# A change to a kernel

A Trainium2 kernel in raw Bass. Each change is traced through the code before it is run; then its result is given, and at the end why.

## The inputs

The reference program's inputs, by name, type and shape:

~~~text
L0_attn_x: float32 [8, 512, 128]
L0_attn_Wq: float32 [128, 128]
L0_attn_bq: float32 [128]
L0_attn_Wk: float32 [128, 128]
L0_attn_bk: float32 [128]
L0_attn_Wv: float32 [128, 128]
L0_attn_bv: float32 [128]
L0_attn_Wo: float32 [128, 128]
L0_attn_bo: float32 [128]
L0_ffn_conv_w: float32 [128, 128, 3]
L0_ffn_conv_b: float32 [128]
L0_ffn_wqkv: float32 [384, 128]
L0_ffn_bqkv: float32 [384]
L0_ffn_wo: float32 [128, 128]
L0_ffn_bo: float32 [128]
L0_ffn_ln1_g: float32 [128]
L0_ffn_ln1_b: float32 [128]
L0_ffn_gate_w: float32 [128, 8]
L0_ffn_gate_b: float32 [8]
L0_ffn_w1: float32 [8, 128, 512]
L0_ffn_b1: float32 [8, 512]
L0_ffn_w2: float32 [8, 512, 128]
L0_ffn_b2: float32 [8, 128]
L0_ffn_ln2_g: float32 [128]
L0_ffn_ln2_b: float32 [128]
~~~

## The kernel

This version passes the check below. Parts that the changes do not touch are left out, as marked.

~~~python
from contextlib import ExitStack
import numpy as np
import concourse.bass as bass
from concourse import mybir
ALU = mybir.AluOpType
ACT = mybir.ActivationFunctionType
AX = mybir.AxisListType
F32 = mybir.dt.float32
F32R = mybir.dt.float32r
BF16 = mybir.dt.bfloat16
B, S, D = 8, 512, 128
H, DH = 16, 8
E, FF = 8, 512
TC = S // 128
FC = FF // 128
G, HG = 4, 4
# ... lines 17 to 25 left out
TICKS = 64
P2_AT = 24
PV_LAG = 5
EXPERTS_AT = 112
DOWN_LAG = 6
# ... lines 31 to 36 left out
    def count(self, per_unit, k):
        return per_unit * self.n + k
def wait(eng, sem, value):
    if isinstance(value, int) and value <= 0:
        return
    eng.wait_ge(sem, value)
def macaron(nc, x, Wq, bq, Wk, bk, Wv, bv, Wo, bo, conv_w, conv_b, wqkv, bqkv, wo, bo2, ln1_g, ln1_b,
            gate_w, gate_b, w1, b1, w2, b2, ln2_g, ln2_b, out):
    with ExitStack() as ctx:
# ... lines 46 to 54 left out
        hid_ps = psum("hid_ps")
        y_ps = psum("y_ps")
        misc = psum("misc")
        w1h, w1l = sb("w1h", [128, E * FF], F32R), sb("w1l", [128, E * FF], F32R)
# ... lines 59 to 91 left out
        x1h, x1l = sb("x1h", [128, S], F32R), sb("x1l", [128, S], F32R)
# ... lines 93 to 116 left out
        dram = [nc.dram_tensor(f"{n}_dram", [3, H, DH, S], BF16).ap() for n in ("q_parts", "k_parts")]
# ... lines 118 to 120 left out
        for n in """
# ... lines 122 to 128 left out
            c_cT c_cTs c_x1 c_x1p c_xn c_xnT c_x1h c_x1f c_x1l gate_out gate_in
            c_gate f_in e_in e_stored m_in m_in2 m_stored c_lg c_gmax c_lg2 c_eg c_gsum c_ginv c_pr c_prT c_prTs
            h_mm h_hi h_full h_lo h_lo_last y_mm y_gated y_acc
            e_T e_t e_zn e_zg e_zb e_x
            m_xn m_xT m_xh m_xl m_q m_mq m_k m_qk m_s m_max m_sc m_ex m_sum m_inv m_wt m_w m_v m_o m_out m_t
            m_x
        """.split():
            assert n not in s, n
            s[n] = sem(n)
        def col(k):
            return cols[:, k:k + 1]
        def chunk(ap, c):
            return ap[:, c * 128:(c + 1) * 128]
        def rows_of(dram, b):
            at = dram[b:b + 1] if isinstance(b, int) else dram[bass.ds(b, 1)]
            return at.rearrange("a (c p) d -> p (a c) d", p=128)
        def chunks(tile):
            return tile[:].rearrange("p (c d) -> p c d", c=TC)
        s["ld_w"] = [sem(f"ld_w{k}") for k in range(GATE_RING)]
        LAST_UNIT = UNITS - 1
# ... lines 149 to 160 stand in the diff
            if back == "mid":
                return MID_FIRST <= i0 < MID_FIRST + B
            return 0 <= i0 - back <= LAST_UNIT
        def wait_misc(pe, tick, i, i0):
            before = [(t, b, n, per, k, 0) for t, b, n, per, k in misc_uses if t < tick]
            earlier = [(t, b, n, per, k, 1) for t, b, n, per, k in misc_uses]
            for t, b, n, per, k, ago in reversed(earlier + before):
                if in_iteration(i0 - ago, b):
                    u = i - ago - (MID_FIRST if b == "mid" else b)
                    name = "a_r1" if n == "a_m3r" else n
                    wait(pe, s[name], per * u + k)
                    return
        def run(eng, iteration):
            for i in (-1, 0, 1):
                iteration(i, i % 2, i)
            for a, b in ((2, MID_FIRST), (MID_FIRST, MID_FIRST + B)):
                with eng.Fori(a, b, 2) as r:
# ... lines 178 to 181 left out
        def walk(i, parity, i0, unit_tick, mid_tick=None):
            for t in range(TICKS):
                if mid_tick and in_iteration(i0, "mid"):
                    mid_tick(t, Unit(i - MID_FIRST, parity), i, i0)
                for back in (2, 1, 0, -1):
                    if in_iteration(i0, back):
                        unit_tick(t + TICKS * back, Unit(i - back, (parity - back) % 2), t, i, i0)
        def staged(k):
            return gate_b128[:, k % GATE_RING, :], s["ld_w"][k % GATE_RING], 16 * (k // GATE_RING + 1)
        def split_of(k):
            if k < E:
                return [w[:, k * FF:(k + 1) * FF] for w in (w1h, w1l)]
            return [w[:, (k - E) * FC:(k - E + 1) * FC, :].rearrange("p f d -> p (f d)") for w in (w2h, w2l)]
        def is_last(T, t, i0):
            return i0 - (T - t) // TICKS == LAST_UNIT
# ... lines 197 to 201 left out
        SPLIT_EVERY = TICKS // (2 * E)
        NM_AT = {17 + 16 * g: g for g in range(G)}
# ... lines 204 to 207 left out
        def _(sp):
            def load(dst, src, name):
                sp.dma_start(dst, src).then_inc(s[name], 16)
# ... lines 211 to 216 left out
            load(vec_rows[V_CONV:V_CONV + 1, :], row(conv_b), "ld_vec")
            load(vec_rows[V_BQ:V_BQ + 2, :], bqkv[0:2 * D].rearrange("(a n) -> a n", a=2), "ld_vec")
            for k, v in ((V_G1, ln1_g), (V_B1, ln1_b), (V_MBQ, bq), (V_MBK, bk), (V_MBV, bv))[0:5]:
                load(vec_rows[k:k + 1, :], row(v), "ld_vec")
            load(vec_rows[V_B2:V_B2 + E, :], b2, "ld_vec")
            load(wqkv_raw, wqkv.rearrange("(j o) i -> o j i", j=3), "ld_qkv")
            load(wo_raw, wo, "ld_wo")
            for k, v in enumerate((Wq, Wk, Wv)):
                load(mws[:, k, :], v, "ld_mid")
            for dst, v in ((bv_b, bqkv[2 * D:3 * D]), (bo_b, bo2), (g2_b, ln2_g),
                           (b2_b, ln2_b), (mbo_b, bo)):
                load(dst[:], v.partition_broadcast(128), "ld_bc")
            load(gb_b[:], gate_b.partition_broadcast(128), "ld_bc")
            load(mwo[:], Wo, "ld_small")
            load(gws[:], gate_w, "ld_small")
            load(stream[B // 2:], x[B // 2:], "ld_x")
            def wait_sp(sem, value):
# ... lines 234 to 240 stand in the diff
                        sp.dma_start(dram[k].rearrange("a h d q -> (h d) a q"), parts[k][:]).then_inc(s["parts_out"], 16)
                if T in LOADS_AT:
                    g = LOADS_AT[T]
                    wait_sp(s["parts_out"], u.count(32, 32))
                    wait_sp(s["a_s2"], (u.n - 1) * 64 + 16 * g + 16)
                    wait_sp(s["pack_zero"], 2)
                    wait_sp(s["pack_in"], u.count(192 * G, 192 * g))
                    hs = slice(g * HG, (g + 1) * HG)
                    for k, packed in ((0, Qp), (1, Kp)):
                        for row, part in enumerate(PART_OF_ROW[k]):
# ... lines 251 to 258 stand in the diff
                        sp.dma_start(Qp[MAX_ROW + part:MAX_ROW + part + 1, g * HG:(g + 1) * HG, :],
                                     m_parts[:, part, :]).then_inc(s["a_m_in"], 16)
                if T == 119:
                    wait_sp(s["c_prTs"], u.count(1, 1))
                    wait_sp(s["gate_in"], u.count(32, 0))
                    sp.dma_start(gate_dram, gateT[:]).then_inc(s["gate_out"], 16)
                for half, at in ((0, 120), (1, 151)):
                    if T == at:
                        es = slice(half * GATE_RING, (half + 1) * GATE_RING)
                        wait_sp(s["gate_out"], u.count(16, 16))
                        wait_sp(s["y_gated"], u.count(8, half * GATE_RING))
                        if i0 < 2:
                            sp.wait_ge(s["set_wl"], 2 * E)
                        wait_sp(s["gate_in"], u.count(32, 16 * half))
                        sp.dma_start(gate_b128[:], gate_dram[es].partition_broadcast(128))\
                            .then_inc(s["gate_in"], 16)
                if T == 18 - TICKS and i0 >= 0:
# ... lines 276 to 281 left out
                        sp.dma_start(chunks(f_xn), rows_of(stream, u.n % B)).then_inc(s["f_in"], 16)
                if T == 180:
                    wait_sp(s["e_stored"], u.count(16, 0))
                    if i0 > MID_FIRST:
                        wait_sp(s["m_stored"], ended_mids(i, i0) * 16 + 16)
                    src = rows_of(x, u.n % B) if i0 < MID_FIRST else rows_of(stream, u.n % B)
                    sp.dma_start(chunks(resid), src).then_inc(s["e_in"], 16)
                if T == 191:
                    wait_sp(s["e_x"], u.count(1, 1))
                    sp.dma_start(rows_of(out, u.n % B), chunks(resid)).then_inc(s["e_stored"], 16)
            def ended_mids(i, i0):
                return i - MID_FIRST + 1 if i0 < MID_FIRST + B else B
            def mid(t, b, i, i0):
                if t == 0:
                    wait_sp(s["e_stored"], (b.n + 1) * 16)
                    wait_sp(s["m_out"], b.count(1, 0))
                    sp.dma_start(chunks(m_xn), rows_of(out, b.n % B)).then_inc(s["m_in"], 16)
# ... lines 299 to 305 stand in the diff
            run(sp, lambda i, p, i0: walk(i, p, i0, tick, mid))
            sp.wait_ge(s["e_stored"], 16 * UNITS)
        @block.gpsimd
        def _(pool):
            pool.memset(ident[:], 0.0).then_inc(s["ident0"], 1)
            pool.wait_ge(s["ident0"], 1)
            pool.affine_select(out=ident[:], in_=ident[:], compare_op=ALU.not_equal, fill=1.0, base=0,
                               pattern=[[-1, 128]], channel_multiplier=1).then_inc(s["ident_ready"], 1)
            pool.memset(Qp[:].bitcast(F32), 0.0).then_inc(s["pack_zero"], 1)
            pool.memset(minus_half[:], -0.5).then_inc(s["heads0"], 1)
            pool.memset(eps_t[:], EPS).then_inc(s["heads0"], 1)
            pool.memset(heads8[:], 1.0).then_inc(s["heads0"], 1)
            pool.wait_ge(s["heads0"], 3)
            blocks = heads8[:].rearrange("p (h d) -> p h d", d=DH)
            pool.affine_select(out=blocks, in_=blocks, compare_op=ALU.is_ge, fill=0.0, base=0,
                               pattern=[[-DH, H], [0, DH]], channel_multiplier=1).then_inc(s["heads1"], 1)
            pool.wait_ge(s["heads1"], 1)
            pool.affine_select(out=blocks, in_=blocks, compare_op=ALU.is_ge, fill=0.0, base=DH - 1,
                               pattern=[[DH, H], [0, DH]], channel_multiplier=-1).then_inc(s["heads_ready"], 1)
            def load_expert(k):
                src = w1[k] if k < E else w2[k - E].rearrange("(f p) d -> p f d", p=128)
                dst, loaded, _ = staged(k)
                if k >= E:
                    dst = dst.rearrange("p (f d) -> p f d", f=FC)
                if k >= GATE_RING:
                    pool.wait_ge(s["set_wl"], k + 1 - GATE_RING)
                pool.dma_start(dst, src).then_inc(loaded, 16)
# ... lines 333 to 336 left out
                wait(pool, s[f"{key}_mv"], n + 1)
                pool.tensor_tensor(ve[:], mv[:, :, 1], eps_t[:], ALU.add).then_inc(s[f"{key}_ve"], 1)
                wait(pool, s[f"{key}_ve"], n + 1)
                pool.tensor_tensor(ve[:], ve[:], minus_half[:], ALU.pow).then_inc(s[f"{key}_rs"], 1)
            def per_chunk(v):
                return v[:].unsqueeze(1).to_broadcast([128, TC, D])
            def tick(T, u, t, i, i0):
                if i0 == 0 and T == t and t % SPLIT_EVERY == 0:
                    k = t // SPLIT_EVERY
                    high, low = split_of(k)
                    pool.wait_ge(s["set_wh"], k + 1)
                    pool.tensor_tensor(low, staged(k)[0], high.bitcast(F32), ALU.subtract).then_inc(s["set_wl"], 1)
                if i0 == 0 and T == t and t % SPLIT_EVERY == 1 and t // SPLIT_EVERY + GATE_RING < 2 * E:
                    load_expert(t // SPLIT_EVERY + GATE_RING)
                if T == 22 - TICKS:
                    inv_std("f", u.n)
                    if i0 < 0:
# ... lines 354 to 360 stand in the diff
                    n = m // 2
                    wait(pool, s["h_hi"], u.count(32, n + 1))
# ... lines 363 to 369 stand in the diff
                    wait(pool, s["y_acc"], u.count(8, e))
                    ya = yacc[u.parity]
                    pool.tensor_tensor(ya[:], ya[:], gated[:], ALU.add).then_inc(s["y_acc"], 1)
                if T == 185:
                    inv_std("e", u.n)
                if T == 187:
                    wait(pool, s["e_zn"], u.count(1, 1))
                    wait(pool, s["g2_half"], 2)
                    pool.tensor_tensor(zn[:].rearrange("p (c d) -> p c d", c=TC),
                                       zn[:].rearrange("p (c d) -> p c d", c=TC), per_chunk(g2_b), ALU.mult)\
                        .then_inc(s["e_zg"], 1)
                    wait(pool, s["e_zg"], u.count(1, 1))
                    pool.tensor_tensor(zn[:].rearrange("p (c d) -> p c d", c=TC),
                                       zn[:].rearrange("p (c d) -> p c d", c=TC), per_chunk(b2_b), ALU.add)\
                        .then_inc(s["e_zb"], 1)
            def mid(t, b, i, i0):
                if t == 4:
                    inv_std("m", b.n)
            run(pool, lambda i, p, i0: walk(i, p, i0, tick, mid))
        @block.scalar
        def _(act):
# ... lines 391 to 398 left out
            def tick(T, u, t, i, i0):
# ... lines 400 to 404 left out
                if T == 26 - TICKS:
                    wait(act, s["f_xT"], u.count(1, 1))
                    wait(act, s["f_conv"], u.count(1, 0))
                    if in_iteration(i0, "mid"):
                        wait(act, s["m_v"], i - MID_FIRST + 1)
                    wait(act, s["zero_v"], 1)
                    act.activation(xh[:, 1:S + 1], misc[:], ACT.Copy).then_inc(s["f_xh"], 1)
                    if i0 < 0:
                        set_up()
                if T == 36 - TICKS:
                    wait(act, s["f_conv"], u.count(1, 1))
                    wait(act, s["f_qk"], u.count(2, 0))
                    act.activation(ch[:], misc[:], ACT.Identity, bias=col(V_CONV)).then_inc(s["f_ch"], 1)
                    wait(act, s["c_x1"], u.n - 1)
                    act.activation(conv[u.parity][:], misc[:], ACT.Identity, bias=col(V_CONV))\
                        .then_inc(s["f_c"], 1)
                for k, at, bias in ((0, 38 - TICKS, V_BQ), (1, 41 - TICKS, V_BK)):
                    if T == at:
                        wait(act, s["f_qk"], u.count(2, k + 1))
# ... lines 424 to 430 stand in the diff
                            act.wait_ge(s["ld_mid"], 48)
                            act.activation(mwh[:], mws, ACT.Copy).then_inc(s["set_mh"], 1)
                if T in NM_AT:
                    g = NM_AT[T]
# ... lines 435 to 442 stand in the diff
                    n, j = divmod(T - P2_AT, HG)
                    wait(act, s["a_s2"], u.count(64, T - P2_AT + 1))
                    wait(act, s["a_pv"], u.count(16, n - 1))
                    act.activation(probs[:, n % 2, j, :], score2[(T - P2_AT) % 2][:], ACT.Exp, scale=SCALE)\
                        .then_inc(s["a_exp"], 1)
                if T - 42 in (0, 16, 32, 48):
                    g = (T - 42) // 16
                    wait(act, s["a_pv"], u.count(16, 4 * g + 4))
                    wait(act, s["a_ctxT"], u.count(4, g))
                    wait(act, s["c_x1"], u.n)
                    act.activation(ctxT[:], ctx_ps[:], ACT.Copy).then_inc(s["a_ctx"], 1)
                if T == 95:
# ... lines 455 to 461 stand in the diff
                if T == 115:
                    wait(act, s["c_lg2"], u.count(1, 1))
                    act.activation(eg[:], lg2[:], ACT.Exp).then_inc(s["c_eg"], 1)
                if T == 118:
                    wait(act, s["c_prT"], u.count(1, 1))
                    wait(act, s["gate_out"], u.count(16, 0))
                    act.activation(gateT[:], misc[0:E, :], ACT.Copy).then_inc(s["c_prTs"], 1)
                m = T - EXPERTS_AT
                if 0 <= m < 64 and m % 2 == 0:
                    n = m // 2
                    wait(act, s["h_mm"], u.count(32, n + 1))
                    wait_lo(act, u, n - 1, is_last(T, t, i0))
                    act.activation(hid[:, n % 2, :], hid_ps[:], ACT.Relu, bias=col(n)).then_inc(s["h_full"], 1)
                if T == 183:
                    wait(act, s["e_T"], u.count(1, 1))
                    if i0 < UNITS + 1:
                        wait(act, s["c_xnT"], u.n + 2)
                    act.activation(zn[:], misc[:], ACT.Copy).then_inc(s["e_t"], 1)
            def mid(t, b, i, i0):
                if t == 8:
# ... lines 482 to 484 left out
                if t == 10:
                    wait(act, s["m_q"], b.count(1, 1))
                    act.activation(mq[:], misc[:], ACT.Identity, bias=col(V_MBQ)).then_inc(s["m_mq"], 1)
                if t == 21:
                    wait(act, s["m_sc"], b.count(1, 1))
                    act.activation(m_xn[:], m_xn[:], ACT.Exp, scale=SCALE).then_inc(s["m_ex"], 1)
            def iteration(i, p, i0):
# ... lines 492 to 494 left out
                walk(i, p, i0, tick, mid)
            run(act, iteration)
        @block.vector
        def _(dve):
# ... lines 499 to 534 left out
                    last = dve.bn_aggr(mv[:, c, :], st[:, c, :])
                last.then_inc(s[f"{key}_mv"], 1)
            def normalise(key, n, dst, src, done):
                _, mv, rs, _ = ln[key]
                wait(dve, s[f"{key}_rs"], n + 1)
                for c in range(TC):
                    last = dve.tensor_scalar(chunk(dst, c), src(c), mv[:, c, 0:1], rs[:, c:c + 1],
                                             ALU.subtract, ALU.mult)
                last.then_inc(s[done], 1)
            def tick(T, u, t, i, i0):
                m = T - EXPERTS_AT - 1
                if 0 <= m < 64 and m % 2 == 0:
                    n = m // 2
                    wait(dve, s["h_full"], u.count(32, n + 1))
                    wait(dve, s["y_mm"], u.count(32, n + 1 - RING))
                    dve.tensor_copy(hidh[:, n % RING, :], hid[:, n % 2, :]).then_inc(s["h_hi"], 1)
                    if is_last(T, t, i0):
# ... lines 552 to 558 stand in the diff
                    wait(dve, s["gate_in"], u.count(32, 16 * (e // GATE_RING + 1)))
                    wait(dve, s["y_acc"], u.count(8, e))
                    dve.scalar_tensor_tensor(out=gated[:], in0=y_ps[:], scalar=col(V_B2 + e),
                                             in1=gate_b128[:, e % GATE_RING, :], op0=ALU.add, op1=ALU.mult)\
                        .then_inc(s["y_gated"], 1)
                if T == 184:
                    wait(dve, s["e_t"], u.count(1, 1))
                    moments("e", u.n, lambda c: chunk(zn, c))
                if T == 186:
                    normalise("e", u.n, zn, lambda c: chunk(zn, c), "e_zn")
                if T == 190:
                    wait(dve, s["e_zb"], u.count(1, 1))
                    wait(dve, s["e_in"], u.count(16, 16))
                    dve.tensor_tensor(resid[:], resid[:], zn[:], ALU.add).then_inc(s["e_x"], 1)
                if 0 <= T < 64:
                    h, qc = divmod(T, TC)
                    g = h // HG
                    wait(dve, s["a_s1"], u.count(64, T + 1))
                    if T % 16 == 0:
# ... lines 578 to 590 stand in the diff
                if T in CTX_AT:
                    g = CTX_AT[T]
                    turned = misc[:].rearrange("p (c j r) -> p c j r", c=TC, j=HG)
                    wait(dve, s["a_ctxT"], u.count(4, g + 1))
                    wait(dve, s["c_cT"], u.count(1, 0))
                    dve.reciprocal(rden[:], turned[:, :, :, DH]).then_inc(s["a_rden"], 1)
                    wait(dve, s["a_rden"], u.count(4, g + 1))
# ... lines 598 to 622 stand in the diff
                    wait(dve, s["c_gate"], u.count(1, 1))
                    dve.tensor_tensor(lg[:], misc[:, 0:TC * E].rearrange("p (c e) -> p c e", c=TC),
                                      gb_b[:].unsqueeze(1).to_broadcast([128, TC, E]), ALU.add)\
                        .then_inc(s["c_lg"], 1)
                    wait(dve, s["c_lg"], u.count(1, 1))
                    dve.tensor_reduce(gmax[:], lg[:], AX.X, ALU.max).then_inc(s["c_gmax"], 1)
                    wait(dve, s["c_gmax"], u.count(1, 1))
                    dve.tensor_tensor(lg2[:], lg[:], gmax[:].unsqueeze(2).to_broadcast([128, TC, E]),
                                      ALU.subtract).then_inc(s["c_lg2"], 1)
                if T == 116:
                    wait(dve, s["c_eg"], u.count(1, 1))
                    dve.tensor_reduce(gsum[:], eg[:], AX.X, ALU.add).then_inc(s["c_gsum"], 1)
                    wait(dve, s["c_gsum"], u.count(1, 1))
                    dve.reciprocal(ginv[:], gsum[:]).then_inc(s["c_ginv"], 1)
                    wait(dve, s["c_ginv"], u.count(1, 1))
                    dve.tensor_tensor(gate[u.parity][:], eg[:], ginv[:].unsqueeze(2).to_broadcast([128, TC, E]),
                                      ALU.mult).then_inc(s["c_pr"], 1)
                if T == 21 - TICKS:
                    wait(dve, s["f_in"], u.count(16, 16))
# ... lines 642 to 666 stand in the diff
                        if i0 < 0 and k == 1:
                            set_up_rest()
                if T == 58 - TICKS:
                    wait(dve, s["f_v"], u.count(1, 1))
                    wait(dve, s["a_pv"], (u.n - 1) * 16)
                    dve.tensor_tensor(V[u.parity][:, :, :, 0:DH],
                                      misc[:].rearrange("p (c h d) -> p c h d", c=TC, h=H),
                                      bv_b[:].rearrange("p (h d) -> p h d", h=H).unsqueeze(1)
                                      .to_broadcast([128, TC, H, DH]), ALU.add).then_inc(s["f_vs"], 1)
            def by_offset(ap):
                return ap.rearrange("p (n s r) -> p n r s", n=NSG, r=DIL)
            def over_steps(v):
                return v[:].unsqueeze(3).to_broadcast([128, NSG, DIL, SEG // DIL])
            def mid(t, b, i, i0):
                if t == 3:
                    wait(dve, s["m_in"], b.count(16, 16))
# ... lines 683 to 689 stand in the diff
                    wait(dve, s["m_k"], b.count(1, 1))
                    wait(dve, s["m_mq"], b.count(1, 1))
                    dve.scalar_tensor_tensor(out=mq[:], in0=misc[:], scalar=col(V_MBK), in1=mq[:],
                                             op0=ALU.add, op1=ALU.mult).then_inc(s["m_qk"], 1)
                if t == 20:
                    wait(dve, s["m_s"], b.count(1, 1))
                    dve.tensor_reduce(mmax[:], by_offset(misc[:]), AX.X, ALU.max).then_inc(s["m_max"], 1)
# ... lines 697 to 703 stand in the diff
                    dve.reciprocal(minv[:], msum[:]).then_inc(s["m_inv"], 1)
                    wait(dve, s["m_inv"], b.count(1, 1))
# ... lines 706 to 737 stand in the diff
                pe.wait_ge(s["ld_conv"], 16)
                for j in range(3):
                    last = pe.transpose(turned_conv[:, j * D:(j + 1) * D], conv_raw[:, :, j], ident[:])
                last.then_inc(s["set_cT"], 1)
                pe.wait_ge(s["ld_qkv"], 16)
                for j in range(3):
                    last = pe.transpose(turned_qkv[:, j * D:(j + 1) * D], wqkv_raw[:, j, :], ident[:])
                last.then_inc(s["set_qT"], 1)
                pe.wait_ge(s["ld_wo"], 16)
                pe.transpose(turned_wo[:, 0:D], wo_raw, ident[:]).then_inc(s["set_oT"], 1)
                pe.wait_ge(s["ld_small"], 32)
                pe.wait_ge(s["set_ql"], 1)
            pe.wait_ge(s["ident_ready"], 1)
            def tick(T, u, t, i, i0):
                p = u.parity
                if T == 26 - TICKS:
                    wait_misc(pe, t, i, i0)
# ... lines 755 to 760 left out
                if T == 36 - TICKS:
                    wait_misc(pe, t, i, i0)
                    wait(pe, s["f_xl"], u.count(1, 1))
                    for j in range(3):
                        last = three(misc[:], cwh[:, j, :], cwl[:, j, :], xh[:, j:j + S], xl[:, j:j + S],
                                     start=(j == 0), stop=(j == 2))
                    last.then_inc(s["f_conv"], 1)
                for k, at in ((0, 38 - TICKS), (1, 41 - TICKS)):
                    if T == at:
                        wait_misc(pe, t, i, i0)
                        wait(pe, s["f_cl"], u.count(1, 1))
                        three(misc[:], qkh[:, k, :], qkl[:, k, :], ch[:], cl[:]).then_inc(s["f_qk"], 1)
                if T == 58 - TICKS:
# ... lines 774 to 776 left out
                        last = pe.matmul(chunk(misc, c), chunk(conv[p], c), wvT[:], start=True, stop=True)
                    last.then_inc(s["f_v"], 1)
                if T in NM_AT:
                    g = NM_AT[T]
                    wait_misc(pe, t, i, i0)
                    wait(pe, s["a_max"], u.count(64, 16 * g + 16))
                    pe.transpose(misc[0:HG * TC, 0:128], negmax[:, g % 2, :], ident[:]).then_inc(s["a_nmT"], 1)
                if T in CTX_AT:
                    g = CTX_AT[T]
                    wait_misc(pe, t, i, i0)
                    wait(pe, s["a_ctx"], u.count(4, g + 1))
                    for c in range(TC):
                        last = pe.transpose(chunk(misc, c), chunk(ctxT, c), ident[:])
                    last.then_inc(s["a_ctxT"], 1)
                if T == 95:
                    wait_misc(pe, t, i, i0)
                    wait(pe, s["a_norm"], u.count(4, 4))
# ... lines 794 to 807 stand in the diff
                        last = pe.transpose(chunk(misc, c), chunk(x1n, c), ident[:])
                    last.then_inc(s["c_xnT"], 1)
                if T == 114:
                    wait_misc(pe, t, i, i0)
                    for c in range(TC):
                        last = pe.matmul(misc[:, c * E:(c + 1) * E], chunk(yacc[p], c), gws[:], start=True, stop=True)
                    last.then_inc(s["c_gate"], 1)
                if T == 118:
                    wait_misc(pe, t, i, i0)
                    wait(pe, s["c_pr"], u.count(1, 1))
                    for c in range(TC):
                        last = pe.transpose(misc[0:E, c * 128:(c + 1) * 128], gate[p][:, c, :], ident[:])
                    last.then_inc(s["c_prT"], 1)
                if T == 183:
                    wait_misc(pe, t, i, i0)
                    wait(pe, s["y_acc"], u.count(8, 8))
                    for c in range(TC):
                        last = pe.transpose(chunk(misc, c), chunk(yacc[p], c), ident[:])
                    last.then_inc(s["e_T"], 1)
                if P2_AT <= T < P2_AT + 64:
                    k = T - P2_AT
                    n, j = divmod(k, HG)
                    g, kc = divmod(n, TC)
# ... lines 831 to 840 left out
                    pe.matmul(score1[T % 2][:], Qp[0:SCORE_ROWS, h, qc * 128:(qc + 1) * 128],
                              Kp[0:SCORE_ROWS, h, :], start=True, stop=True).then_inc(s["a_s1"], 1)
                k = T - P2_AT - PV_LAG
                if 0 <= k < 64 and k % HG == 0:
                    n = k // HG
                    g, kc = divmod(n, TC)
                    wait(pe, s["a_exp"], u.count(64, 4 * n + 4))
                    if n == 0:
                        wait(pe, s["f_vs"], u.count(1, 1))
                        wait(pe, s["zero_v"], 1)
                    if kc == 0:
                        wait(pe, s["a_ctx"], u.count(4, g))
                    for j in range(HG):
                        last = pe.matmul(ctx_ps[32 * j:32 * j + DH + 1, :], V[p][:, kc, g * HG + j, :],
                                         probs[:, n % 2, j, :], start=(kc == 0), stop=(kc == TC - 1))
                    last.then_inc(s["a_pv"], 1)
                m = T - EXPERTS_AT
# ... lines 858 to 869 stand in the diff
                    e, f = divmod(n, FC)
                    wait_lo(pe, u, n + 1, is_last(T, t, i0))
                    if f == 0:
                        wait(pe, s["y_gated"], u.count(8, e))
                        if i0 < 2:
                            wait(pe, s["set_wl"], 2 * E)
                    three(y_ps[:], w2h[:, n, :], w2l[:, n, :], hidh[:, n % RING, :], hidl[:, n % RING, :],
                          start=(f == 0), stop=(f == FC - 1)).then_inc(s["y_mm"], 1)
            def mid(t, b, i, i0):
                if t == 8:
                    wait_misc(pe, t, i, i0)
                    wait(pe, s["m_xn"], b.count(1, 1))
# ... lines 882 to 888 stand in the diff
                        three(misc[:], mwh[:, k, :], mwl[:, k, :], mxh, mxl).then_inc(s[done], 1)
                if t == 20:
# ... lines 891 to 897 stand in the diff
                        last = pe.matmul(chunk(misc, c), chunk(m_xn, c), mwo[:], start=True, stop=True)
                    last.then_inc(s["m_out"], 1)
            run(pe, lambda i, p, i0: walk(i, p, i0, tick, mid))
_INS = ["L0_attn_x", "L0_attn_Wq", "L0_attn_bq", "L0_attn_Wk", "L0_attn_bk", "L0_attn_Wv", "L0_attn_bv",
        "L0_attn_Wo", "L0_attn_bo", "L0_ffn_conv_w", "L0_ffn_conv_b", "L0_ffn_wqkv", "L0_ffn_bqkv", "L0_ffn_wo",
        "L0_ffn_bo", "L0_ffn_ln1_g", "L0_ffn_ln1_b", "L0_ffn_gate_w", "L0_ffn_gate_b", "L0_ffn_w1", "L0_ffn_b1",
        "L0_ffn_w2", "L0_ffn_b2", "L0_ffn_ln2_g", "L0_ffn_ln2_b"]
def kernel(**inputs):
    import concourse.bacc as bacc
    from concourse.bass_utils import run_bass_kernel_spmd
    nc = bacc.Bacc("TRN2", target_bir_lowering=False, num_devices=1)
    arrays, args = {}, []
    for name in _INS:
        a = np.ascontiguousarray(inputs[name])
        arrays[f"in_{name}"] = a
        args.append(nc.dram_tensor(f"in_{name}", a.shape, mybir.dt.from_np(a.dtype), kind="ExternalInput").ap())
    args.append(nc.dram_tensor("out", (B, S, D), F32, kind="ExternalOutput").ap())
    macaron(nc, *args)
    return run_bass_kernel_spmd(nc, [arrays], core_ids=[0]).results[0]["out"]
~~~

## The check

Each version is built for the chip and then run in the instruction-level simulator with its race detector on. The run must end, and the outputs must be finite and agree with the reference within bounds. A version can fail by a data race, a semaphore race, a deadlock, NaN or inf, wrong values, a read of memory that it has not written, or a refusal by the build. The simulator fills memory that was never written with NaN and refuses most reads of bytes that still belong to an earlier tile.

## Change 1, to the kernel above

~~~diff
--- before.py
+++ after.py
@@ -149,12 +149,12 @@
         misc_uses = sorted(
             [(17 + 16 * g - TICKS * b, b, "a_m3r", 4, g + 1) for g, b in ((0, 0), (1, 0), (2, 0), (3, 1))]
             + [(44 + 16 * g - TICKS * b, b, "a_norm", 4, g + 1) for g, b in ((0, 0), (1, 0), (2, 1), (3, 1))]
-            + [(31, 1, "c_cTs", 1, 1), (34, 1, "c_x1p", 1, 1), (46, 1, "c_x1f", 1, 1), (50, 1, "c_lg", 1, 1),
+            + [(31, 1, "c_cTs", 1, 1), (35, 1, "c_x1p", 1, 1), (45, 1, "c_x1h", 1, 1), (50, 1, "c_lg", 1, 1),
                (54, 1, "c_prTs", 1, 1), (55, 2, "e_t", 1, 1)]
             + [(26, -1, "f_xl", 1, 1), (36, -1, "f_cl", 1, 1), (38, -1, "f_r1", 2, 1), (41, -1, "f_r1", 2, 2),
                (58, -1, "f_vs", 1, 1)]
             + [(8, "mid", "m_xl", 1, 1), (10, "mid", "m_mq", 1, 1), (14, "mid", "m_qk", 1, 1),
-               (20, "mid", "m_sc", 1, 1), (23, "mid", "m_o", 1, 1), (27, "mid", "m_t", 1, 1)],
+               (20, "mid", "m_sc", 1, 1), (24, "mid", "m_o", 1, 1), (29, "mid", "m_t", 1, 1)],
             key=lambda use: use[0])
         assert len({use[0] for use in misc_uses}) == len(misc_uses)
         def in_iteration(i0, back):
@@ -234,7 +234,7 @@
                 wait(sp, sem, value)
                 sp.sem_inc(s["held_sp"], 1)
             def tick(T, u, t, i, i0):
-                for k, at in ((0, 40 - TICKS), (1, 43 - TICKS)):
+                for k, at in ((0, 42 - TICKS), (1, 45 - TICKS)):
                     if T == at:
                         wait_sp(s["f_p3"], u.count(2, k + 1))
                         wait_sp(s["pack_in"], u.count(192 * G, 0))
@@ -251,8 +251,8 @@
                             sp.dma_start(packed[row * DH:(row + 1) * DH, hs, :],
                                          dram[k][part, hs, :, :].rearrange("h d q -> d h q"))\
                                 .then_inc(s["pack_in"], 16)
-                if T - 2 in NM_AT:
-                    g = NM_AT[T - 2]
+                if T - 4 in NM_AT:
+                    g = NM_AT[T - 4]
                     wait_sp(s["a_m3"], u.count(4, g + 1))
                     wait_sp(s["pack_zero"], 2)
                     for part in range(3):
@@ -299,7 +299,7 @@
                 if t == 20:
                     wait_sp(s["e_stored"], (i - 2) * 16)
                     sp.dma_start(chunks(resid), rows_of(out, b.n % B)).then_inc(s["m_in2"], 16)
-                if t == 30:
+                if t == 33:
                     wait_sp(s["m_x"], b.count(1, 1))
                     sp.dma_start(rows_of(stream, b.n % B), chunks(resid)).then_inc(s["m_stored"], 16)
             sp.sem_inc(s["m_stored"], 16)
@@ -354,7 +354,7 @@
                         pool.wait_ge(s["ld_bc"], 16 * 6)
                         pool.tensor_scalar(g2_b[:], g2_b[:], 0.5, None, ALU.mult).then_inc(s["g2_half"], 1)
                         pool.tensor_scalar(b2_b[:], b2_b[:], 0.5, None, ALU.mult).then_inc(s["g2_half"], 1)
-                if T == 100:
+                if T == 101:
                     inv_std("c", u.n)
                 m = T - EXPERTS_AT - 1
                 if 0 <= m < 64 and m % 2 == 0 and not is_last(T, t, i0):
@@ -363,7 +363,7 @@
                     wait(pool, s["y_mm"], u.count(32, n + 1 - RING))
                     pool.tensor_tensor(hidl[:, n % RING, :], hid[:, n % 2, :], hidh[:, n % RING, :].bitcast(F32),
                                        ALU.subtract).then_inc(s["h_lo"], 1)
-                m = T - EXPERTS_AT - DOWN_LAG - 7
+                m = T - EXPERTS_AT - DOWN_LAG - 8
                 if 0 <= m < 64 and m % 8 == 0:
                     e = m // 8
                     wait(pool, s["y_gated"], u.count(8, e + 1))
@@ -424,7 +424,7 @@
                         wait(act, s["parts_out"], u.count(32, 0))
                         act.activation(parts[k][:, 0, :], misc[:], ACT.Identity, bias=col(bias))\
                             .then_inc(s["f_p1"], 1)
-                    if T == at + 1:
+                    if T == at + 2:
                         wait(act, s["f_r1"], u.count(2, k + 1))
                         act.activation(parts[k][:, 1, :], rest[:], ACT.Copy).then_inc(s["f_p2"], 1)
                         if i0 < 0 and k == 1:
@@ -435,8 +435,8 @@
                     wait(act, s["a_nmT"], u.count(4, g + 1))
                     wait(act, s["a_m_in"], u.count(48 * G, 48 * g))
                     act.activation(m_parts[:, 0, :], misc[0:HG * TC, 0:128], ACT.Copy).then_inc(s["a_m1"], 1)
-                if T - 1 in NM_AT:
-                    g = NM_AT[T - 1]
+                if T - 2 in NM_AT:
+                    g = NM_AT[T - 2]
                     wait(act, s["a_r1"], u.count(4, g + 1))
                     act.activation(m_parts[:, 1, :], m_rest[:], ACT.Copy).then_inc(s["a_m2"], 1)
                 if P2_AT <= T < P2_AT + 64:
@@ -455,7 +455,7 @@
                     wait(act, s["c_cT"], u.count(1, 1))
                     act.activation(ctxT[:], misc[:], ACT.Copy).then_inc(s["c_cTs"], 1)
                 if T == 110:
-                    wait(act, s["c_xnT"], u.count(1, 1))
+                    wait(act, s["c_x1f"], u.count(1, 1))
                     wait(act, s["h_mm"], u.count(32, 0))
                     act.activation(x1h[:], misc[:], ACT.Identity, bias=col(V_B1), scale=col(V_G1))\
                         .then_inc(s["c_x1h"], 1)
@@ -552,7 +552,7 @@
                         wait(dve, s["h_hi"], u.count(32, n + 1))
                         dve.tensor_tensor(hidl[:, n % RING, :], hid[:, n % 2, :],
                                           hidh[:, n % RING, :].bitcast(F32), ALU.subtract).then_inc(s["h_lo_last"], 1)
-                m = T - EXPERTS_AT - DOWN_LAG - 6
+                m = T - EXPERTS_AT - DOWN_LAG - 7
                 if 0 <= m < 64 and m % 8 == 0:
                     e = m // 8
                     wait(dve, s["y_mm"], u.count(32, 4 * e + 4))
@@ -578,13 +578,13 @@
                         wait(dve, s["a_nmT"], u.count(4, g - 1))
                     dve.tensor_reduce(negmax[:, g % 2, T % 16:T % 16 + 1], score1[T % 2][:], AX.X, ALU.max,
                                       negate=True).then_inc(s["a_max"], 1)
-                if T in NM_AT:
-                    g = NM_AT[T]
+                if T - 1 in NM_AT:
+                    g = NM_AT[T - 1]
                     wait(dve, s["a_m1"], u.count(4, g + 1))
                     dve.tensor_tensor(m_rest[:], misc[0:HG * TC, 0:128], m_parts[:, 0, :], ALU.subtract)\
                         .then_inc(s["a_r1"], 1)
-                if T - 1 in NM_AT:
-                    g = NM_AT[T - 1]
+                if T - 3 in NM_AT:
+                    g = NM_AT[T - 3]
                     wait(dve, s["a_m2"], u.count(4, g + 1))
                     dve.tensor_tensor(m_parts[:, 2, :], m_rest[:], m_parts[:, 1, :], ALU.subtract)\
                         .then_inc(s["a_m3"], 1)
@@ -598,25 +598,25 @@
                     dve.tensor_tensor(ctxs[:, :, g * HG:(g + 1) * HG, :], turned[:, :, :, 0:DH],
                                       rden[:].unsqueeze(3).to_broadcast([128, TC, HG, DH]), ALU.mult)\
                         .then_inc(s["a_norm"], 1)
-                if T == 98:
+                if T == 99:
                     wait(dve, s["c_x1"], u.count(1, 1))
                     wait(dve, s["e_x"], u.n - 1)
                     dve.tensor_tensor(x1n[:].rearrange("p (c d) -> p c d", c=TC),
                                       misc[:].rearrange("p (c d) -> p c d", c=TC),
                                       bo_b[:].unsqueeze(1).to_broadcast([128, TC, D]), ALU.add)\
                         .then_inc(s["c_x1p"], 1)
-                if T == 99:
+                if T == 100:
                     wait(dve, s["c_x1p"], u.count(1, 1))
                     moments("c", u.n, lambda c: chunk(x1n, c))
-                if T == 101:
+                if T == 102:
                     normalise("c", u.n, x1n, lambda c: chunk(x1n, c), "c_xn")
-                if T == 110:
-                    wait(dve, s["c_x1h"], u.count(1, 1))
+                if T == 109:
+                    wait(dve, s["c_xnT"], u.count(1, 1))
                     wait(dve, s["e_T"], u.n - 1)
                     dve.tensor_scalar(yacc[u.parity][:], misc[:], col(V_G1), col(V_B1), ALU.mult, ALU.add)\
                         .then_inc(s["c_x1f"], 1)
                 if T == 111:
-                    wait(dve, s["c_x1f"], u.count(1, 1))
+                    wait(dve, s["c_x1h"], u.count(1, 1))
                     dve.tensor_tensor(x1l[:], yacc[u.parity][:], x1h[:].bitcast(F32), ALU.subtract)\
                         .then_inc(s["c_x1l"], 1)
                 if T == 114:
@@ -642,25 +642,25 @@
                     moments("f", u.n, lambda c: chunk(f_xn, c))
                 if T == 23 - TICKS:
                     normalise("f", u.n, f_xn, lambda c: chunk(f_xn, c), "f_xn")
-                if T == 26 - TICKS:
+                if T == 27 - TICKS:
                     wait(dve, s["f_xh"], u.count(1, 1))
                     dve.tensor_tensor(xl[:, 1:S + 1], misc[:], xh[:, 1:S + 1].bitcast(F32), ALU.subtract)\
                         .then_inc(s["f_xl"], 1)
                     if i0 < 0:
                         set_up()
-                if T == 36 - TICKS:
+                if T == 37 - TICKS:
                     wait(dve, s["f_c"], u.count(1, 1))
                     dve.scalar_tensor_tensor(out=cl[:], in0=misc[:], scalar=col(V_CONV),
                                              in1=ch[:].bitcast(F32), op0=ALU.add, op1=ALU.subtract)\
                         .then_inc(s["f_cl"], 1)
                 for k, at, bias in ((0, 38 - TICKS, V_BQ), (1, 41 - TICKS, V_BK)):
-                    if T == at:
+                    if T == at + 1:
                         wait(dve, s["f_p1"], u.count(2, k + 1))
                         wait(dve, s["f_p3"], u.count(2, k))
                         dve.scalar_tensor_tensor(out=rest[:], in0=misc[:], scalar=col(bias),
                                                  in1=parts[k][:, 0, :], op0=ALU.add, op1=ALU.subtract)\
                             .then_inc(s["f_r1"], 1)
-                    if T == at + 1:
+                    if T == at + 3:
                         wait(dve, s["f_p2"], u.count(2, k + 1))
                         dve.tensor_tensor(parts[k][:, 2, :], rest[:], parts[k][:, 1, :], ALU.subtract)\
                             .then_inc(s["f_p3"], 1)
@@ -683,7 +683,7 @@
                     moments("m", b.n, lambda c: chunk(m_xn, c))
                 if t == 5:
                     normalise("m", b.n, m_xn, lambda c: chunk(m_xn, c), "m_xn")
-                if t == 8:
+                if t == 9:
                     wait(dve, s["m_xh"], b.count(1, 1))
                     dve.tensor_tensor(mxl, misc[:], mxh.bitcast(F32), ALU.subtract).then_inc(s["m_xl"], 1)
                 if t == 14:
@@ -697,7 +697,7 @@
                     wait(dve, s["m_max"], b.count(1, 1))
                     dve.tensor_tensor(by_offset(m_xn[:]), by_offset(misc[:]), over_steps(mmax), ALU.subtract)\
                         .then_inc(s["m_sc"], 1)
-                if t == 22:
+                if t == 23:
                     wait(dve, s["m_ex"], b.count(1, 1))
                     dve.tensor_reduce(msum[:], by_offset(m_xn[:]), AX.X, ALU.add).then_inc(s["m_sum"], 1)
                     wait(dve, s["m_sum"], b.count(1, 1))
@@ -706,32 +706,34 @@
                     wait(dve, s["mask_ready"], 1)
                     dve.tensor_tensor(mwt[:], minv[:], dil_mask[:].unsqueeze(1).to_broadcast([128, NSG, DIL]),
                                       ALU.mult).then_inc(s["m_wt"], 1)
-                if t == 22:
+                if t == 24:
                     wait(dve, s["m_wt"], b.count(1, 1))
                     dve.tensor_tensor(by_offset(m_xn[:]), by_offset(m_xn[:]), over_steps(mwt), ALU.mult)\
                         .then_inc(s["m_w"], 1)
-                if t == 23:
+                if t == 25:
                     wait(dve, s["m_v"], b.count(1, 1))
                     wait(dve, s["m_w"], b.count(1, 1))
                     dve.scalar_tensor_tensor(out=m_xn[:], in0=misc[:], scalar=col(V_MBV), in1=m_xn[:],
                                              op0=ALU.add, op1=ALU.mult).then_inc(s["m_o"], 1)
-                if t == 27:
+                if t == 30:
                     wait(dve, s["m_out"], b.count(1, 1))
                     dve.tensor_tensor(mq[:].rearrange("p (c d) -> p c d", c=TC),
                                       misc[:].rearrange("p (c d) -> p c d", c=TC),
                                       mbo_b[:].unsqueeze(1).to_broadcast([128, TC, D]), ALU.add)\
                         .then_inc(s["m_t"], 1)
-                if t == 29:
+                if t == 32:
                     wait(dve, s["m_t"], b.count(1, 1))
                     wait(dve, s["m_in2"], b.count(16, 16))
                     dve.tensor_tensor(resid[:], resid[:], mq[:], ALU.add).then_inc(s["m_x"], 1)
             run(dve, lambda i, p, i0: walk(i, p, i0, tick, mid))
         @block.tensor
         def _(pe):
-            def three(dst, hi, lo, rhi, rlo, start=True, stop=True):
+            def three(dst, hi, lo, rhi, rlo, start=True, stop=True, before_rlo=None):
                 pe.matmul(dst, hi, rhi, start=start, stop=False)
-                pe.matmul(dst, hi, rlo, start=False, stop=False)
-                return pe.matmul(dst, lo, rhi, start=False, stop=stop)
+                pe.matmul(dst, lo, rhi, start=False, stop=False)
+                if before_rlo:
+                    wait(pe, *before_rlo)
+                return pe.matmul(dst, hi, rlo, start=False, stop=stop)
             def set_up():
                 pe.wait_ge(s["ld_vec"], 16 * (E + 8))
                 pe.transpose(turned_vec[:, 0:NV], vec_rows, ident[0:NV, 0:NV]).then_inc(s["set_vT"], 1)
@@ -794,14 +796,14 @@
                     for c in range(TC):
                         last = pe.transpose(chunk(misc, c), ctxs[:, c, :, :].rearrange("p h d -> p (h d)"), ident[:])
                     last.then_inc(s["c_cT"], 1)
-                if T == 98:
+                if T == 99:
                     wait_misc(pe, t, i, i0)
                     wait(pe, s["c_cTs"], u.count(1, 1))
                     for c in range(TC):
                         pe.matmul(chunk(misc, c), chunk(ctxT, c), woT[:], start=True, stop=False)
                         last = pe.matmul(chunk(misc, c), chunk(conv[p], c), ident[:], start=False, stop=True)
                     last.then_inc(s["c_x1"], 1)
-                if T == 110:
+                if T == 109:
                     wait_misc(pe, t, i, i0)
                     wait(pe, s["c_xn"], u.count(1, 1))
                     for c in range(TC):
@@ -858,12 +860,13 @@
                 if 0 <= m < 64 and m % 2 == 0:
                     n = m // 2
                     if n == 0:
-                        wait(pe, s["c_x1l"], u.count(1, 1))
+                        wait(pe, s["c_x1h"], u.count(1, 1))
                     if i0 < 2:
                         wait(pe, s["set_wl"], E)
                     wait(pe, s["h_full"], u.count(32, n))
                     w = slice(n * 128, (n + 1) * 128)
-                    three(hid_ps[:], w1h[:, w], w1l[:, w], x1h[:], x1l[:]).then_inc(s["h_mm"], 1)
+                    three(hid_ps[:], w1h[:, w], w1l[:, w], x1h[:], x1l[:],
+                          before_rlo=(s["c_x1l"], u.count(1, 1)) if n == 0 else None).then_inc(s["h_mm"], 1)
                 m = T - EXPERTS_AT - DOWN_LAG
                 if 0 <= m < 64 and m % 2 == 0:
                     n = m // 2
@@ -882,7 +885,7 @@
                     for c in range(TC):
                         last = pe.transpose(chunk(misc, c), chunk(m_xn, c), ident[:])
                     last.then_inc(s["m_xT"], 1)
-                for k, at, done in ((0, 10, "m_q"), (1, 14, "m_k"), (2, 23, "m_v")):
+                for k, at, done in ((0, 10, "m_q"), (1, 14, "m_k"), (2, 24, "m_v")):
                     if t == at:
                         wait_misc(pe, t, i, i0)
                         wait(pe, s["m_xl"], b.count(1, 1))
@@ -891,7 +894,7 @@
                     wait_misc(pe, t, i, i0)
                     wait(pe, s["m_qk"], b.count(1, 1))
                     pe.matmul(misc[:], heads8[:], mq[:], start=True, stop=True).then_inc(s["m_s"], 1)
-                if t == 27:
+                if t == 29:
                     wait_misc(pe, t, i, i0)
                     wait(pe, s["m_o"], b.count(1, 1))
                     for c in range(TC):
~~~

### Trace

1. The hunks, in order.
 - `misc_uses`: c_x1p moves from 34 to 35; the c_x1f entry at 46 becomes c_x1h at 45; mid m_o moves 23→24 and m_t 27→29. Touches bank `misc`.
 - SP: parts stores move to 42/45-TICKS; m_parts DMA moves to NM+4; mid store moves to t=33.
 - Pool: inv_std("c") at 101; the gated add lags 8.
 - ACT: f_p2 at at+2; a_m2 at NM+2; x1h now waits on c_x1f.
 - DVE: y_gated lags 7; a_r1 at NM+1; a_m3 at NM+3; c_x1p 99, moments 100, normalise 102, x1f 109 (waits c_xnT); x1l waits c_x1h; f_xl 27, f_cl 37, f_r1 at+1, f_p3 at+3 (all less TICKS); mid steps at 9, 23, 24, 25, 30, 32.
 - PE: `three` issues hi·rlo last, with an optional wait; c_x1 at 99; c_xnT at 109; the n==0 expert wait is split; m_v at 24; m_out at 29.

2. `misc_uses` times: 1, 8, 10, 12, 14, 17, 20, 24, 26, 28, 29, 31, 33, 35, 36, 38, 41, 44, 45, 49, 50, 54, 55, 58, 60. That is 25 distinct values, so the assert holds. PE blocks agree: 99-64=35, 109-64=45, mid 24 and 29.

3. Is c_x1h the last reader of the c_xnT result? DVE at T=109 reads `misc` and signals c_x1f. ACT at 110 does `wait(act, s["c_x1f"], u.count(1, 1))`, then reads `misc` and signals c_x1h. PE's next use, at 50, waits on c_x1h. Both reads precede it, and they do not overlap each other in the bank. Then x1l waits on c_x1h, which follows c_x1f, so both its inputs are ready.

4. Expert n=0: the first two matmuls read x1h after c_x1h, and the third reads x1l after `wait(pe, *before_rlo)` on c_x1l. `start` is on the first matmul and `stop` on the last, so the accumulation group in the bank is unchanged. Later n follow on the same in-order PE. This closes.

5. Front chain: PE 36, ACT 36, DVE 37 (f_cl), PE 38, ACT 38 (f_p1), DVE 39 (f_r1), ACT 40 (f_p2), DVE 41 (f_p3), SP 42. For k=1: PE 41 waits on f_r1 from 39, then ACT 41, DVE 42, ACT 43, DVE 44, SP 45. `rest` is rewritten at 42 after f_p3 of k=0, itself after ACT's read. LOADS_AT is in a line left out, so whether a load tick falls before the store at 45-TICKS cannot be told.

6. Mid chain: PE 24, DVE 24 (m_w), DVE 25 (m_o), PE 26 waits on m_o, ACT 26, DVE 27 (f_xl), PE 28 waits on f_xl, DVE 28 (a_norm), PE 29 (m_out), DVE 30 (m_t), PE 31 waits on m_t. SP 33 waits on m_x from 32. Each producer stands in an earlier tick than the next PE use of `misc`.

7. Gate chain: y_mm for e has its last matmul at T=118+8e+6=124+8e; DVE gates at 125+8e; PE's next f=0 is at 126+8e and waits on y_gated; Pool adds at 126+8e. For e=7: 124, 181, 182; PE at 183 waits on y_acc. `gated` is rewritten only after y_acc reaches e. This closes.

8. Max chain: PE transposes at T=NM, ACT writes part 0 at NM, DVE does a_r1 at NM+1. The `misc_uses` entry still names a_m3r, which `name = "a_r1" if n == "a_m3r" else n` turns into a_r1. The next PE use of `misc` after each: g=0: 17→20, and a_r1 is at 18. g=1: 33→35, and a_r1 is at 34. g=3: T=65 is t=1, next 8, and a_r1 is at t=2. g=2: 49→50, and a_r1 is at T=50, the same tick as the next use. That one needs the order inside tick 50.

9. Does DVE issue a_r1 for g=2 before it needs c_gate? `walk` runs `for back in (2, 1, 0, -1)`, so at t=50 the back=1 unit (T=114) is emitted before the back=0 unit (T=50). For DVE at T=114 the first printed wait is `wait(dve, s["c_gate"], u.count(1, 1))`. Only afterwards, for back=0, comes `if T - 1 in NM_AT:` with NM_AT[49]=2, which increments a_r1.
 The PE at t=50, back=1, T=114 runs `wait_misc(pe, t, i, i0)` before its matmuls. With t=50, `before` ends with (49, 0, "a_m3r", 4, 3), and `in_iteration(i0, 0)` is true when i0 is a unit. So PE waits for a_r1 ≥ 4*i+3.

10. Real numbers.
 - i=0: back=1 gives unit -1, which is not in the iteration, so neither T=114 block exists and a_r1 reaches 3 at t=50. It then reaches 4 in iteration 1, at t=2, by unit 0's T=66.
 - i=1: unit 0 has T=114 and unit 1 has T=50. Unit 1 raises a_r1 to 5 (t=18) and 6 (t=34). At t=50 PE waits for a_r1 ≥ 7 before c_gate for unit 0. DVE waits for c_gate ≥ 1 and holds unit 1's seventh a_r1 behind that wait.
 c_gate is still 0, since only PE's T=114 block raises it. a_r1 is incremented only by DVE. The Trainium skill describes the VectorE queue as strict FIFO and says matmuls start and complete in program order, so neither side can step past its wait.

11. Could `wait_misc` choose another entry? It walks `reversed(earlier + before)`, so the latest earlier use in this iteration is tried first: 49, b=0, true at i0=1. It returns after that one wait. Before the change a_r1 for g=2 stood at T=49, one tick ahead of DVE's T=114, and the wait could be met. The cycle is new.

12. Similar same-tick cases: the use at 35 follows a_r1 at 34; the one at 45 follows a_norm at 44; the one at 55 follows c_prTs at 54. m_parts goes out by SP at 21+16g, after a_m3 at 20+16g and before P2's first use at 24+16g. No other inversion shows in the printed lines.

13. Weighing: the other moved reads of `misc` close through their named semaphores, and no unordered access shows up before iteration 1. The cycle is independent of timing: in iteration 1, DVE at T=114 waits for PE's c_gate, while PE waits for the a_r1 that DVE issues later in the same tick. The forecast is a hang in the second unit's iteration, before any output is stored. The one open point, LOADS_AT, could only add another hang.

Verdict before the run: it deadlocks (chance of passing: 3 in 100).

### Result

The version deadlocked.

~~~text
DeadlockException: Deadlock detected!
simulate(): machine quiescent with 37 timeline(s) still parked — deadlock:
  core 0 I-12124: parked on SemWait { wait: SyncWait { sync_type: semaphore, id: 170, ant_name: Some("a_r1"), wait_mode: sem_ge_imm, wait_value: Some(7), wait_reg: None }, receive_overhead_ns: 29 }
  core 0 I-1708: parked on SemWait { wait: SyncWait { sync_type: semaphore, id: 209, ant_name: Some("h_hi"), wait_mode: sem_ge_imm, wait_value: Some(2), wait_reg: None }, receive_overhead_ns: 35 }
  core 0 I-337: parked on SemWait { wait: SyncWait { sync_type: semaphore, id: 172, ant_name: Some("a_m3"), wait_mode: sem_ge_imm, wait_value: Some(7), wait_reg: None }, receive_overhead_ns: 0 }
  core 0 I-3528: parked on SemWait { wait: SyncWait { sync_type: semaphore, id: 208, ant_name: Some("h_mm"), wait_mode: sem_ge_imm, wait_value: Some(2), wait_reg: None }, receive_overhead_ns: 8 }
[cut]
~~~

## Trying a fix

Steps 9 and 10 found this: the first parked wait, a_r1 at 7, is PE's at T=114 in iteration 1, and a_m3 at 7 is SP's behind it. The other numbers are not assigned; the message is cut. The gate must follow a_r1's tick on both engines.

~~~diff
--- before.py
+++ after.py
@@ -150,5 +150,5 @@
             [(17 + 16 * g - TICKS * b, b, "a_m3r", 4, g + 1) for g, b in ((0, 0), (1, 0), (2, 0), (3, 1))]
             + [(44 + 16 * g - TICKS * b, b, "a_norm", 4, g + 1) for g, b in ((0, 0), (1, 0), (2, 1), (3, 1))]
-            + [(31, 1, "c_cTs", 1, 1), (35, 1, "c_x1p", 1, 1), (45, 1, "c_x1h", 1, 1), (50, 1, "c_lg", 1, 1),
+            + [(31, 1, "c_cTs", 1, 1), (35, 1, "c_x1p", 1, 1), (45, 1, "c_x1h", 1, 1), (51, 1, "c_lg", 1, 1),
                (54, 1, "c_prTs", 1, 1), (55, 2, "e_t", 1, 1)]
             + [(26, -1, "f_xl", 1, 1), (36, -1, "f_cl", 1, 1), (38, -1, "f_r1", 2, 1), (41, -1, "f_r1", 2, 2),
@@ -620,5 +620,5 @@
                     dve.tensor_tensor(x1l[:], yacc[u.parity][:], x1h[:].bitcast(F32), ALU.subtract)\
                         .then_inc(s["c_x1l"], 1)
-                if T == 114:
+                if T == 115:
                     wait(dve, s["c_gate"], u.count(1, 1))
                     dve.tensor_tensor(lg[:], misc[:, 0:TC * E].rearrange("p (c e) -> p c e", c=TC),
@@ -810,5 +810,5 @@
                         last = pe.transpose(chunk(misc, c), chunk(x1n, c), ident[:])
                     last.then_inc(s["c_xnT"], 1)
-                if T == 114:
+                if T == 115:
                     wait_misc(pe, t, i, i0)
                     for c in range(TC):
~~~

DVE now reaches a_r1 in tick 50, and PE asks for it in tick 51. Moving DVE's block alone would likely leave a cycle: its T=50 reduction waits for a_s1 from PE's score matmul, behind PE's gate. Tick 51 is free in misc_uses; c_lg still precedes 54, and ACT's T=115 wait follows DVE in the same tick without a return edge. LOADS_AT and the set-up code, both left out, remain the risk. Chance of passing: 86 in 100.

The patched version passed the check.

The run confirms that the patched schedule ends with values within bounds; nothing was run on a chip. The patch cures the fault and gives up only one tick of gate spacing. "The gate must follow a_r1's tick" is too strong: taking the DVE subtraction back to `if T in NM_AT:`, where the passing kernel had it, should also serve (not run). The a_s1 cycle rests on left-out lines, and no run moved DVE's block alone.

## Why change 1 failed

Each engine's stream holds its waits in emission order, and `walk` fixes that order inside a tick. Before the change, a_r1 for g=2 stood one tick ahead of DVE's gate block, so the wait on that block's gate result stood behind it. The Trainium skill gives VectorE a strict FIFO queue and has matmuls run in program order, so a chip would hang too (not run).

The trace in hindsight. The forecast was right, and steps 8 to 11 decided it.

Step 3 is false in "PE's next use, at 50, waits on c_x1h". Where the back=0 unit exists, the next use is at 49 and takes that wait; the use at 50 waits on a_r1, as step 11 says.

Step 7 is false in "For e=7: 124": 124+8·7 is 180, still before 181.

Steps 5 and 13 left LOADS_AT open, since its definition is left out. The run of the patched version reports no fault there; the stores at T = 42 - TICKS and 45 - TICKS are unchanged in it.

To carry over. When a producer is moved later on its engine, check every wait that then stands in front of it, in the ticks passed over and, where several units share a tick, by the emission order inside its new tick: none may need, directly or through other engines, an increment that is issued only after a wait for the moved one.
